# A change to a kernel

A Trainium2 kernel in raw Bass. Each change is traced through the code before it is run; then its result is given, and at the end why.

## The inputs

From the reference program:

~~~python
kernel_name = 'mk_adaln_ffn_d2_seqx_r8_1b144c'
~~~

The reference program's inputs, by name, type and shape:

~~~text
x: float32 [16, 128, 128]
cond_64: float32 [16, 64]
fside_16xSxS_0: float32 [16, 128, 128]
mask_BxS_bf1: bool [16, 128]
mask_BxS_bk0: bool [16, 128]
L0_cond_g_norm: float32 [128]
L0_cond_Wq: float32 [128, 1024]
L0_cond_Wkv: float32 [128, 128]
L0_cond_q_scale: float32 [64]
L0_cond_k_scale: float32 [64]
L0_cond_null_attn_bias: float32 [16]
L0_cond_w0: float32 [1, 128]
L0_cond_b0: float32 [128]
L0_cond_g0: float32 [128]
L0_cond_w1: float32 [128, 128]
L0_cond_b1: float32 [128]
L0_cond_g1: float32 [128]
L0_cond_w2: float32 [128, 16]
L0_cond_b2: float32 [16]
L0_cond_Wout: float32 [1024, 128]
L0_cond_g_out: float32 [128]
L0_ffn_ln1_g: float32 [128]
L0_ffn_ln1_b: float32 [128]
L0_ffn_w1: float32 [512, 128]
L0_ffn_b1: float32 [512]
L0_ffn_ln2_g: float32 [512]
L0_ffn_ln2_b: float32 [512]
L0_ffn_w2: float32 [128, 512]
L0_ffn_b2: float32 [128]
L1_cond_g_in: float32 [128]
L1_cond_null_attn_bias: float32 [16]
L1_cond_Wq: float32 [128, 1024]
L1_cond_Wkv: float32 [128, 128]
L1_cond_Wo: float32 [1024, 128]
L1_cond_g_out: float32 [128]
L1_ffn_gate_w: float32 [8, 128]
L1_ffn_gate_b: float32 [8]
L1_ffn_W1: float32 [8, 128, 512]
L1_ffn_b1: float32 [8, 512]
L1_ffn_W2: float32 [8, 512, 128]
L1_ffn_b2: float32 [8, 128]
~~~

## The kernel

This version passes the check below. Parts that the changes do not touch are left out, as marked.

~~~python
from contextlib import ExitStack
import concourse.bass as bass
from concourse import mybir
F32 = mybir.dt.float32
BF16 = mybir.dt.bfloat16
U32 = mybir.dt.uint32
I32 = mybir.dt.int32
U8 = mybir.dt.uint8
ALU = mybir.AluOpType
ACT = mybir.ActivationFunctionType
X_AXIS = mybir.AxisListType.X
P = 128
NB = 16
HEADS = 16
DH = 64
HIDDEN = 512
FB = HIDDEN // P
EXPERTS = 8
CAP = 320
TOPK = 2
# ... lines 21 to 26 left out
ROW = P + EXPERTS + 1 + TOPK
SIDES = [(0, 1, 2), (3, 4)]
PIECES = [(0, 2, 0, P, 0, 0), (2, 3, 0, DH, 0, 2 * P), (2, 3, DH, P, 1, 0), (3, TILES, 0, P, 1, DH)]
# ... lines 30 to 43 stand in the diff
MASKED = -1e20
LN_EPS = 1e-5
def build(nc, a, out):
    ctx = ExitStack()
    with ctx:
        def sb(name, shape, dt=F32):
            return ctx.enter_context(nc.sbuf_tensor(name, shape, dt))
# ... lines 51 to 61 left out
        X = sb("X", [P, NB, P])
        Y = sb("Y", [P, NB, ROW])
        ident = sb("ident", [P, P])
        ones = sb("ones", [P, P])
# ... lines 66 to 68 left out
        cols = sb("cols", [P, P])
# ... lines 70 to 72 left out
        Wo = [sb("Wo0", [P, 8, P]), sb("Wo1", [P, 8, P + EXPERTS])]
        bias = [sb("bias0", [P, BIAS_AT[-1]]), sb("bias1", [P, BIAS_AT[-1]])]
# ... lines 75 to 82 left out
        nk0 = sb("nk0", [P, 1])
        w1_raw = sb("w1_raw", [P, FB, P])
# ... lines 85 to 95 stand in the diff
        rel_w2 = sb("rel_w2", [P, HEADS])
        rel_b2 = sb("rel_b2", [HEADS, 1])
# ... lines 98 to 106 left out
        gate_rows = sb("gate_rows", [EXPERTS, P])
        gated = sb("gated", [P, EXPERTS])
# ... lines 109 to 111 left out
        stats = sb("stats", [P, NB, 6])
        mv = sb("mv", [P, NB, 2])
        ve = sb("ve", [P, NB])
        rstd = sb("rstd", [P, NB])
# ... lines 116 to 118 left out
        xn = sb("xn", [P, 2, P])
        xnT = [sb("xnT0", [P, P]), sb("xnT1", [P, P])]
        qsq = sb("qsq", [P, HEADS + 1, DH])
# ... lines 122 to 124 left out
        qn = sb("qn", [P, HEADS * DH])
# ... lines 126 to 132 left out
        psum_row = sb("psum_row", [P, UNITS, 4])
        rsum = sb("rsum", [P, UNITS, 4])
        pn = [sb(f"pn{i}", [P, 4, P]) for i in range(2)]
# ... lines 136 to 149 stand in the diff
        lsum = sb("lsum", [P, NB])
        prob = sb("prob", [P, NB, EXPERTS])
# ... lines 152 to 167 left out
        wide_buf = sb("wide_buf", [P, TOPK * NB * P])
# ... lines 169 to 172 left out
        eW2 = [sb("eW20", [P, FB, P]), sb("eW21", [P, FB, P])]
        xb = [sb(f"xb{i}", [P, TILES, ROW]) for i in range(2)]
        xbT = sb("xbT", [P, BOTH])
# ... lines 176 to 185 stand in the diff
        psO = pb("psO", [P, 512])
        psA = pb("psA", [P, 512])
        V_AT = [P + DH, P]
        KT_AT = [2 * P, P + DH]
# ... lines 190 to 197 stand in the diff
        late_in = sem("late_in")
        net_in = sem("net_in")
        ffnw_in = sem("ffnw_in")
        attw_in = sem("attw_in")
        table_in = sem("table_in")
        rel_out = sem("rel_out")
        rel_in = sem("rel_in")
        scratch_out = sem("scratch_out")
        const_done = sem("const_done")
        pool_step = sem("pool_step")
        dve_step = sem("dve_step")
        names = ["xn_ready", "xnT_psum", "xnT_ready", "kv_psum", "q_psum", "k_ready", "v_read", "v_ready", "kT_psum",
# ... lines 210 to 212 left out
                 "y_done", "kk_null", "bias_ready"]
        s = {n: sem(n) for n in names}
# ... lines 215 to 223 stand in the diff
                  "e_T_psum", "e_T", "e_h_psum", "e_h_act", "e_h_dve", "e_y_psum", "e_y_add", "e_y",
# ... lines 225 to 238 left out
        def over(eng, count, body, first=2, last=2):
            for t in range(first):
                body(t, t % 2)
            with eng.Fori(first // 2, (count - last) // 2) as k:
                body(2 * k, 0)
                body(2 * k + 1, 1)
            for t in range(count - last, count):
                body(t, t % 2)
        def held(eng, semaphore, value):
            if not (isinstance(value, int) and value <= 0):
                eng.wait_ge(semaphore, value)
        def apart(eng, *waits):
            values = [v if isinstance(v, int) else eng.to_reg(v) for _, v in waits]
            eng.wait_ge(const_done, CONSTS)
            for (semaphore, _), v in zip(waits, values):
                if not isinstance(v, int) or v > 0:
                    eng.wait_ge(semaphore, v)
        def arrived(e, i, count):
            return count * (e // 2 + 1) if isinstance(e, int) else (e - i) * (count // 2) + count
        def no(t, value):
            return isinstance(t, int) and t == value
        @block.sync
        def _(sp):
            n_rows = 0
            def row(name, r0, n=1, k=P, at_col=0):
                nonlocal n_rows
                src = a[name]
                src = at(src, src.offset, [[k, n], [1, k]])
                sp.dma_start(rows[r0:r0 + n, at_col:at_col + k], src).then_inc(rows_in, 16)
                n_rows += 1
            def spread(dst, name, k, done, offset=0):
                src = a[name]
                sp.dma_start(dst, at(src, src.offset + offset, [[0, P], [1, k]])).then_inc(done, 16)
# ... lines 272 to 277 left out
            sp.dma_start(X[:], a["x"].rearrange("b n d -> n b d")).then_inc(x_in, 16)
# ... lines 279 to 281 left out
            row("L0_ffn_ln1_b", C_LN1B)
            row("L0_ffn_ln2_g", C_LN2G, 4)
# ... lines 284 to 289 stand in the diff
                sp.dma_start(rows[C_NK:C_NK + 1, d * DH:(d + 1) * DH], c[0:1, :]).then_inc(rows_in, 16)
                row("L0_cond_q_scale", C_QS, 1, DH, d * DH)
# ... lines 292 to 308 left out
            for layer in range(2):
                wo = a["L0_cond_Wout" if layer == 0 else "L1_cond_Wo"]
                sp.dma_start(Wq[layer][:], a[f"L{layer}_cond_Wq"]).then_inc(attw_in, 16)
                sp.dma_start(Wkv[layer][:], a[f"L{layer}_cond_Wkv"]).then_inc(attw_in, 16)
                sp.dma_start(Wo[layer][:, :, 0:P], wo.rearrange("(j p) d -> p j d", p=P)).then_inc(attw_in, 16)
            for e in range(2):
                sp.dma_start(Wkk[:, e, :], a["L1_cond_Wkv"][:, 0:DH]).then_inc(attw_in, 16)
            sp.dma_start(w1_raw[:], a["L0_ffn_w1"].rearrange("(j p) d -> p j d", p=P)).then_inc(ffnw_in, 16)
            sp.dma_start(w2_raw[:], a["L0_ffn_w2"].rearrange("p (j h) -> p j h", j=FB)).then_inc(ffnw_in, 16)
            sp.wait_ge(rel_out, 17)
            for u in range(UNITS):
                for m in range(4):
                    for hh in range(2):
                        sp.dma_start(unit_bias(0, u)[QB * m:QB * (m + 1), hh, :, 1:WIDTH[u]],
# ... lines 323 to 329 stand in the diff
            spread(gate_b[:], "L1_ffn_gate_b", EXPERTS, late_in)
            spread(mb2[:].rearrange("p e d -> p (e d)"), "L1_ffn_b2", EXPERTS * P, late_in)
            sp.dma_start(gate_rows[:], a["L1_ffn_gate_w"]).then_inc(late_in, 16)
# ... lines 333 to 382 left out
        def _(pool):
            pool.memset(ident[:], 0.0).then_inc(const_done, 1)
            pool.memset(ones[:], 1.0).then_inc(const_done, 1)
            pool.memset(ones_bf[:], 1.0).then_inc(const_done, 1)
            pool.memset(half[:], -0.5).then_inc(const_done, 1)
            pool.memset(rel_tab[:], FAR).then_inc(const_done, 1)
            pool.memset(kk[0][:], 0.0).then_inc(const_done, 1)
            pool.memset(kk[1][:], 0.0).then_inc(const_done, 1)
            pool.memset(mask[0][:], 0.0).then_inc(const_done, 1)
# ... lines 392 to 398 stand in the diff
                               base=0, channel_multiplier=-1).then_inc(const_done, 1)
            pool.iota(pos_i[:], pattern=[[0, 1]], base=P - 1, channel_multiplier=-1).then_inc(const_done, 1)
            pool.iota(io_i[:], pattern=[[1, EXPERTS]], base=0, channel_multiplier=0).then_inc(const_done, 1)
            pool.iota(trash_i[:], pattern=[[0, 1]], base=SLOTS, channel_multiplier=1).then_inc(const_done, 1)
            pool.iota(tok_i[:], pattern=[[P, NB]], base=0, channel_multiplier=1).then_inc(const_done, 1)
            pool.iota(ept[:], pattern=[[0, 1]], base=TOKENS, channel_multiplier=1).then_inc(const_done, 1)
            pool.wait_ge(const_done, CONSTS)
            pool.tensor_copy(empty[:, ID_AT:ID_AT + 1].bitcast(I32), ept[:]).then_inc(scratch_out, 1)
            pool.tensor_copy(Y[:, :, ID_AT:ID_AT + 1].bitcast(I32), tok_i[:].unsqueeze(2)).then_inc(scratch_out, 1)
            def rsqrt(dst, src, k, done, count=1):
                pool.tensor_tensor(dst, src, half[:, 0:k], ALU.pow).then_inc(done, count)
# ... lines 410 to 427 left out
            def q_norm(b):
                for h, (lo, hi) in enumerate(((0, 9), (9, HEADS + 1))):
                    pool.wait_ge(s["ss_step"], 4 * b + 2 * h + 2)
                    rsqrt(qrn[:, lo:hi], qssc[:, lo:hi], hi - lo, s["rn_ready"])
            def values_set(layer, b, i):
                B = b + NB * layer
                pool.wait_ge(s["v_read"], B + 1)
                held(pool, s["out_psum"], 4 * B - 4)
                pool.tensor_tensor(vp[i][:], vs[:], vnull[:], ALU.subtract).then_inc(s["v_ready"], 1)
# ... lines 437 to 439 left out
            def input_rstd(w, n, t, i):
                apart(pool, (s[f"{w}_var"], n + 1))
                rsqrt(rstd[:, bass.ds(t, 1)], run[w][2][:, i:i + 1], 1, s[f"{w}_rstd"])
# ... lines 443 to 459 left out
            def attention(layer):
                def batch(b, i):
# ... lines 462 to 472 left out
                    if layer == 0 and not (no(b, 0) or no(b, 1) or no(b, 2)):
                        input_rstd("h", b - 3, b - 3, 1 - i)
# ... lines 475 to 487 stand in the diff
                        scatter(GROUPS[1][0] + b - NB + 2, 1)
# ... lines 489 to 491 left out
                if layer == 0:
                    input_rstd("h", NB - 1, NB - 1, 1)
# ... lines 494 to 508 stand in the diff
            def send(e, i):
# ... lines 510 to 517 left out
        def _(pe):
            pe.wait_ge(const_done, CONSTS)
# ... lines 520 to 534 left out
            def turn_ternary():
                pe.wait_ge(s["tern_ready"], 2)
                for i in range(2):
                    for j in range(FB):
                        m = pe.transpose(psT[:, i, j * P:(j + 1) * P], tern[:, i, j * P:(j + 1) * P], ident[:])
                m.then_inc(s["ternT_psum"], 1)
                pe.wait_ge(s["ffnw_ready"], 2)
            def turn_input(layer, b, i):
                B = b + NB * layer
                pe.wait_ge(s["xn_ready"], B + 1)
                held(pe, s["y_done"], B - 3)
                held(pe, s["kk_ready"], B)
                held(pe, s["v_read"], B)
                pe.transpose(psA[:, 0:P], xn[:, i, :], ident[:]).then_inc(s["xnT_psum"], 1)
# ... lines 549 to 571 left out
            def turn_keys(b, i):
                pe.wait_ge(s["k_ready"], b + 1)
                pe.transpose(psA[:, 2 * P:3 * P], kd[i][:].rearrange("p a d -> p (a d)"), ident[:]).then_inc(
                    s["kT_psum"], 1)
            def turn_queries(b):
                for h in range(2):
                    pe.wait_ge(s["qn_ready"], 2 * b + h + 1)
                    for j in range(4):
                        m = pe.transpose(psQ[:, h, j * P:(j + 1) * P], qn[:, (4 * h + j) * P:(4 * h + j + 1) * P],
                                         ident[:])
                    m.then_inc(s["qT_psum"], 1)
# ... lines 583 to 640 left out
            def attention(layer):
                def batch(b, i):
# ... lines 643 to 646 left out
                    for u in range(UNITS):
# ... lines 648 to 662 left out
                        if layer == 1 and isinstance(b, int) and b == NB - 4 and u == 3:
                            pe.wait_ge(s["q_ready"], b + NB + 2)
# ... lines 665 to 738 stand in the diff
                pe.wait_ge(s[f"e_x{i}"], arrived(e, i, 16 * len(PIECES)))
                held(pe, s["e_T"], 2 * e)
# ... lines 741 to 765 left out
        def _(act):
# ... lines 767 to 773 left out
            def ternary_T():
# ... lines 775 to 780 stand in the diff
                held(act, s["q_psum"], 2 * B - 2)
                c = C_GN0 if layer == 0 else C_GIN1
                act.activation(xnT[i][:], psA[:, 0:P], ACT.Copy, scale=cols[:, c:c + 1]).then_inc(
                    s["xnT_ready"], 1)
            def squares(b):
# ... lines 786 to 788 left out
                for h in range(2):
                    act.wait_ge(s["q_psum"], 2 * b + h + 1)
                    act.activation(qsq[:, 1 + 8 * h:9 + 8 * h, :], psQ[:, h, :].rearrange("p (h d) -> p h d", d=DH),
                                   ACT.Square).then_inc(s["sq_ready"], 1)
            def queries(layer, b, i):
                B = b + NB * layer
                held(act, s["scores_psum"], 4 * B - 4)
                for h in range(2):
# ... lines 797 to 800 left out
                    m = act.activation(qT[i][:, h].rearrange("p u m q -> p m u q"),
                                       psQ[:, h, :].rearrange("p (m u q) -> p m u q", u=UNITS, q=QB), ACT.Copy,
                                       scale=1.0 if layer == 0 else DH ** -0.5)
# ... lines 804 to 825 left out
            def attention(layer):
                def batch(b, i):
                    n = 4 * (b + NB * layer)
                    first, last = no(b, 0), no(b, NB - 1)
                    for u in range(UNITS):
# ... lines 831 to 842 left out
                        if layer == 1 and u == 1 and not last:
                            keys_T(layer, b + 1, 1 - i)
                        if layer == 1 and u == 1 and no(b, NB - 4):
# ... lines 846 to 898 stand in the diff
                act.wait_ge(s["e_T_psum"], e + 1)
                held(act, s["e_h_psum"], 8 * e)
                act.copy(xbT[:, 0:4 * P], psT[:, 0, :]).then_inc(s["e_T"], 1)
                act.copy(xbT[:, 4 * P:BOTH], psT[:, 1, 0:P]).then_inc(s["e_T"], 1)
            def hidden(e, blocks):
                for j in blocks:
                    act.wait_ge(s["e_h_psum"], 8 * e + 2 * j + 1)
                    act.activation(hm[:, j, 0:CAP], psH[j % 2][0][:, 0:CAP], ACT.Relu,
                                   bias=cols[:, bass.ds(4 * e + (C_MB1 + j), 1)]).then_inc(s["e_h_act"], 1)
            def scaled(e, i, c):
                act.wait_ge(s["e_y_add"], 2 * e + c + 1)
                for t in SIDES[c]:
                    act.activation(yb[i][:, t, :], yb[i][:, t, :], ACT.Copy,
                                   scale=tags[i][:, t, 1:2]).then_inc(s["e_y"], 1)
# ... lines 913 to 925 left out
        def _(dve):
            steps = 0
            def step(ins):
                nonlocal steps
                ins.then_inc(dve_step, 1)
                steps += 1
                dve.wait_ge(dve_step, steps)
# ... lines 933 to 970 left out
            dve.tensor_copy(cols[:, 0:N_ROWS], psA[:, 0:N_ROWS]).then_inc(s["cols_ready"], 1)
# ... lines 972 to 979 left out
            def null_keys(column):
                for i in range(2):
                    for e in range(2):
                        half_of = slice(DH * e, DH * (e + 1))
                        dve.tensor_copy(kk[i][half_of, e, 0:1], column[half_of]).then_inc(s["kk_null"], 1)
# ... lines 985 to 996 left out
            def normed(t):
                return mv[:, t, 0:1], rstd[:, bass.ds(t, 1)]
# ... lines 999 to 1008 left out
            def input_norm(layer, b, i):
                B = b + NB * layer
                held(dve, s["xnT_psum"], B - 1)
                mean, r = normed(b)
                dve.tensor_scalar(xn[:, i, :], X[:, b, :], mean, r, ALU.subtract, ALU.mult).then_inc(
                    s["xn_ready"], 1)
# ... lines 1015 to 1024 left out
            def keys_in(b, i):
                dve.wait_ge(s["kv_psum"], b + 1)
                dve.wait_ge(s["rn_ready"], 2 * b + 1)
                held(dve, s["kT_psum"], b - 1)
                k_raw = psA[:, P:P + DH].unsqueeze(1).broadcast_to([P, 2, DH])
                dve.scalar_tensor_tensor(kd[i][:], k_raw, qrn[:, 0:1], kqs[:].unsqueeze(1).broadcast_to([P, 2, DH]),
                                         ALU.mult, ALU.mult).then_inc(s["k_ready"], 1)
            def sum_squares(b, h):
                lo, hi = (0, 9) if h == 0 else (9, HEADS + 1)
                dve.wait_ge(s["sq_ready"], 2 * b + h + 1)
                dve.tensor_reduce(qss[:, lo:hi], qsq[:, lo:hi, :], X_AXIS, ALU.add).then_inc(s["ss_step"], 1)
                dve.wait_ge(s["ss_step"], 4 * b + 2 * h + 1)
                dve.tensor_scalar(qssc[:, lo:hi], qss[:, lo:hi], 1e-24, None, ALU.max).then_inc(s["ss_step"], 1)
# ... lines 1038 to 1048 left out
                dve.tensor_tensor(sc[u][:], unit_psum(u), unit_masked(i, u), ALU.add).then_inc(s["scores_ready"], 1)
# ... lines 1050 to 1074 left out
                dve.tensor_copy(Y[:, b, 0:4 * P - y0], psA[:, y0:4 * P]).then_inc(s["y_done"], 1)
            def moments(w, n, i):
                apart(dve, (s[f"{w}_stat"], 2 * n + 1))
                dve.bn_aggr(run[w][1][:, i, :], run[w][0][:, i, :]).then_inc(s[f"{w}_stat"], 1)
# ... lines 1079 to 1084 left out
            def input_stats(w, src, t, i, written):
                apart(dve, written)
                dve.bn_stats(run[w][0][:, i, :], src[:, t, 0:P]).then_inc(s[f"{w}_stat"], 1)
            def input_variance(w, t, i):
                variance(w, t, i)
                dve.tensor_copy(mv[:, t, :], run[w][1][:, i, :])
# ... lines 1091 to 1112 left out
            def attention(layer):
                def batch(b, i):
# ... lines 1115 to 1118 left out
                    for u in range(UNITS):
# ... lines 1120 to 1163 left out
                        if layer == 1 and last:
                            if u == 0:
                                route_logits(1)
                            if u == 1:
# ... lines 1168 to 1184 stand in the diff
                project_out(layer, NB - 2, 0)
                moments("o", NB - 2 + NB * layer, 0)
                divide(n - 1, 3)
                variance("o", NB - 2 + NB * layer, 0)
# ... lines 1189 to 1200 stand in the diff
                lo, hi = GROUPS[g]
# ... lines 1202 to 1206 left out
                dve.tensor_tensor(le[:, lo:hi], lg[:, lo:hi], wide(lgm[:, lo:hi], te, 2), ALU.add).then_inc(
                    s["r_le"], 1)
            def route_top(g):
# ... lines 1210 to 1212 left out
                for t in range(lo, hi):
                    ins = dve.max(top[:, t, :], le[:, t, :])
                step(ins)
                for t in range(lo, hi):
                    ins = dve.max_index(topi[:, t, :], top[:, t, :], le[:, t, :])
# ... lines 1218 to 1229 left out
            def route_slots(g, h):
# ... lines 1231 to 1234 left out
                dve.tensor_tensor(posn[:, lo:hi].rearrange("p t c e -> p (t c e)"), psQ[:, h, 0:k],
                                  oh_bf[:, lo:hi].rearrange("p t c e -> p (t c e)"), ALU.mult).then_inc(
# ... lines 1237 to 1241 left out
                step(dve.scalar_tensor_tensor(dest[:, lo:hi], dest[:, lo:hi], trash[:], keep[:, lo:hi],
                                              ALU.subtract, ALU.mult))
# ... lines 1244 to 1314 stand in the diff
            route_slots(2, 1)
# ... lines 1316 to 1372 left out
~~~

## The check

Each version is built for the chip and then run in the instruction-level simulator with its race detector on. The run must end, and the outputs must be finite and agree with the reference within bounds. A version can fail by a data race, a semaphore race, a deadlock, NaN or inf, wrong values, a read of memory that it has not written, or a refusal by the build. The simulator fills memory that was never written with NaN and refuses most reads of bytes that still belong to an earlier tile.

## Change 1, to the kernel above

~~~diff
--- before.py
+++ after.py
@@ -30,14 +30,15 @@
 SENDS = [(0, 0, P, 0), (2, DH, P, 1), (1, 0, P, 0), (3, 0, P, 1), (2, 0, DH, 0), (4, 0, P, 1)]
 GROUPS = [(0, 9), (9, 12), (12, NB)]
 QB = 32
+QUADS = NB // 4
 UNITS = P // QB
 KEYS = P + 2
 WIDTH = [QB * (u + 1) + 1 for u in range(UNITS)]
 BIAS_AT = [4 * sum(WIDTH[:u]) for u in range(UNITS + 1)]
-CONSTS = 18
-ROWS_DMAS = 16
+CONSTS = 19
+ROWS_DMAS = 17
 BCAST_DMAS = 14
-LATE_DMAS = 7
+LATE_DMAS = 6
 REL_DMAS = 8
 SCRATCH_ALL = 2 + 16 * (TOPK + TOPK * NB // 4)
 FAR = -1e30
@@ -85,11 +86,14 @@
         w2_raw = sb("w2_raw", [P, FB, P])
         w1T = sb("w1T", [P, HIDDEN])
         w2T = sb("w2T", [P, FB, P])
+        w2g = sb("w2g", [P, FB, P + 1])
+        c1 = sb("c1", [P, P])
+        c2 = sb("c2", [P, P])
+        nwm = sb("nwm", [P, 1])
         tern = sb("tern", [P, 2, HIDDEN])
         wabs = sb("wabs", [P, 2])
         wmean = sb("wmean", [P, 2])
         wscale = sb("wscale", [P, 2])
-        fb1 = sb("fb1", [P, HIDDEN])
         fb2 = sb("fb2", [P, P])
         rel_rows = sb("rel_rows", [P, 5, P])
         rel_w1 = sb("rel_w1", [P, P])
@@ -136,14 +140,14 @@
         PT = [sb(f"PT{i}", [P, 2, 2, P]) for i in range(2)]
         OT = [sb(f"OT{i}", [P, 8, UNITS, QB]) for i in range(2)]
         z = sb("z", [P, 2, HIDDEN])
-        hT = [sb("hT0", [P, P]), sb("hT1", [P, P])]
-        gn = sb("gn", [P, 2, HIDDEN])
-        gnT = [sb("gnT0", [P, FB, P]), sb("gnT1", [P, FB, P])]
-        zst = sb("zst", [P, 2, 6])
-        zmv = sb("zmv", [P, 2, 2])
-        zve = sb("zve", [P, 2])
-        zrstd = sb("zrstd", [P, 2])
-        ffo = sb("ffo", [P, P])
+        hT = sb("hT", [P, 2, HIDDEN])
+        gT1 = sb("gT1", [P, FB, HIDDEN])
+        fst = sb("fst", [P, NB, 2])
+        fms = sb("fms", [P, 4])
+        zve = sb("zve", [P, 4])
+        zrstd = sb("zrstd", [P, 4])
+        zs = sb("zs", [P, 4])
+        ffo = sb("ffo", [P, 4, P])
         lg = sb("lg", [P, NB, EXPERTS])
         lgm = sb("lgm", [P, NB])
         le = sb("le", [P, NB, EXPERTS])
@@ -176,10 +180,15 @@
         hm = sb("hm", [P, FB, BOTH])
         tags = [sb(f"tags{i}", [P, TILES + 1, 2]) for i in range(2)]
         yb = [v[:, 0:BOTH].rearrange("p (t d) -> p t d", t=TILES)
-              for v in (gn[:].rearrange("p i d -> p (i d)"), qn[:])]
+              for v in (hT[:].rearrange("p i d -> p (i d)"), qn[:])]
         masked_bias = [wide_buf[:, i * BIAS_AT[-1]:(i + 1) * BIAS_AT[-1]] for i in range(2)]
         back = wide_buf[:].rearrange("p (c t d) -> p c t d", c=TOPK, t=NB)
-        WoT = hm[:].rearrange("p j r -> p (j r)")[:, 0:8 * P].rearrange("p (j d) -> p j d", j=8)
+        WoT = qsq[:].rearrange("p h d -> p (h d)")[:, 0:8 * P].rearrange("p (j d) -> p j d", j=8)
+        xn4 = z[:].rearrange("p i (t d) -> p i t d", d=P)
+        gT = [hm[:].rearrange("p j r -> p (j r)")[:, 0:FB * HIDDEN].rearrange("p (j r) -> p j r", j=FB), gT1[:]]
+        sq = ([qn[:, j * HIDDEN:(j + 1) * HIDDEN] for j in range(2)]
+              + [wide_buf[:, 2 * BIAS_AT[-1] + j * HIDDEN:2 * BIAS_AT[-1] + (j + 1) * HIDDEN] for j in range(2)])
+        ssum = tern
         psS = pb("psS", [P, 2, 512])
         psT = pb("psT", [P, 2, 512])
         psQ = pb("psQ", [P, 2, 512])
@@ -190,8 +199,8 @@
         Y_AT = [3 * P, 3 * P - EXPERTS]
         psH = [[psQ[:, 0, :], psQ[:, 1, :]], [psO[:], psA[:]]]
         C_GN0, C_GIN1, C_LN1G, C_LN1B, C_LN2G, C_LN2B, C_MB1 = 0, 1, 2, 3, 4, 8, 12
-        C_VN, C_NK, C_QS, C_KS, C_GO1 = 44, 45, 46, 47, 48
-        N_ROWS = 49
+        C_VN, C_NK, C_QS, C_KS, C_GO1, C_FB1 = 44, 45, 46, 47, 48, 49
+        N_ROWS = 53
         rows_in = sem("rows_in")
         x_in = sem("x_in")
         bcast_in = sem("bcast_in")
@@ -215,9 +224,11 @@
         for n in ["cols_psum", "wabs_ready", "rel_s_ready", "rel_n_ready", "rel_psum", "rel_T_ready",
                   "tern_ready", "ternT_psum", "masks_ready", "setup_read", "ffnw_ready", "cols_ready"]:
             s[n] = sem(n)
-        for n in ["f_h", "f_h_psum", "f_hT", "f_z_psum", "f_z_ready", "f_gelu", "f_stat", "f_var", "f_rstd",
-                  "f_gn", "f_gnT_psum", "f_gnT", "f_o_psum", "f_o_step"]:
+        for n in ["f_h", "f_h_psum", "f_hT", "f_z_psum", "f_gelu", "f_sq", "f_add", "f_ss", "f_w2g", "f_c_psum",
+                  "f_c", "f_c2", "f_o_psum", "f_o_read", "f_var", "f_rstd", "f_x"]:
             s[n] = sem(n)
+        def f_bank(t):
+            return [psS[:, 0, :], psS[:, 1, :], psO[:], psT[:, (t // 4 + 1) % 2, :]][t % 4]
         for n in ["ln_var", "ln_rstd", "g_T_psum", "g_rows", "g_WoT", "g_psum", "g_ready", "r_le", "r_exp",
                   "r_oh", "r_pos_read", "r_pos_psum", "r_pay", "slots_out0", "slots_out1",
                   "e_w0", "e_w1", "e_x0", "e_x1",
@@ -284,6 +295,7 @@
             row("L0_ffn_ln2_b", C_LN2B, 4)
             row("L1_ffn_b1", C_MB1, 32)
             row("L1_cond_g_out", C_GO1)
+            row("L0_ffn_b1", C_FB1, 4)
             for d in range(2):
                 c = a["cond_64"]
                 sp.dma_start(rows[C_VN:C_VN + 1, d * DH:(d + 1) * DH], c[1:2, :]).then_inc(rows_in, 16)
@@ -323,7 +335,6 @@
                                      at(rel_d, (8 * hh + 2 * m) * QB * 2 * P + P - 1 - QB * u,
                                         [[2 * P - 1, QB], [QB * 2 * P, 2], [1, WIDTH[u] - 1]])).then_inc(
                                             rel_in, 16)
-            spread(fb1[:], "L0_ffn_b1", HIDDEN, late_in)
             spread(fb2[:], "L0_ffn_b2", P, late_in)
             spread(g_out[0][:], "L0_cond_g_out", P, late_in)
             spread(g_out[1][:], "L1_cond_g_out", P, late_in)
@@ -392,7 +403,8 @@
             pool.memset(mask[1][:], 0.0).then_inc(const_done, 1)
             pool.memset(empty[:], 0.0).then_inc(const_done, 1)
             pool.memset(zero_row[:], 0.0).then_inc(const_done, 1)
-            pool.wait_ge(const_done, 11)
+            pool.memset(w2g[:, :, P:P + 1], 1.0 / HIDDEN).then_inc(const_done, 1)
+            pool.wait_ge(const_done, 12)
             pool.affine_select(ident[:], ident[:], pattern=[[-1, P]], compare_op=ALU.not_equal, fill=1.0,
                                base=0, channel_multiplier=1).then_inc(const_done, 1)
             pool.affine_select(before_bf[:], ones_bf[:], pattern=[[1, P]], compare_op=ALU.is_gt, fill=0.0,
@@ -475,13 +487,6 @@
                     if layer == 1 and isinstance(b, int) and b >= NB - 3:
                         for t in range(3 * (b - NB + 3), 3 * (b - NB + 4)):
                             scatter(t, 0)
-                if layer == 0:
-                    q_norm(0)
-                    pool.wait_ge(rel_in, 16 * 32)
-                    pool.wait_ge(s["masks_ready"], 1)
-                for u in range(UNITS):
-                    mask_bias(layer, 0, u, 0)
-                values_set(layer, 0, 0)
                 over(pool, NB, batch, 4, 4 if layer else 2)
                 for b in (NB - 2, NB - 1):
                     if layer == 1:
@@ -494,15 +499,39 @@
                 else:
                     for t in range(GROUPS[1][0] + 2, GROUPS[1][1]):
                         scatter(t, 1)
+            def attention_in(layer):
+                if layer == 0:
+                    q_norm(0)
+                    pool.wait_ge(rel_in, 16 * 32)
+                    pool.wait_ge(s["masks_ready"], 1)
+                for u in range(UNITS):
+                    mask_bias(layer, 0, u, 0)
+                values_set(layer, 0, 0)
+            attention_in(0)
             attention(0)
-            def f_norm(t, i):
-                pool.wait_ge(s["f_var"], t + 1)
-                rsqrt(zrstd[:, i:i + 1], zve[:, i:i + 1], 1, s["f_rstd"])
-                if not (no(t, 0) or no(t, 1) or no(t, 2)):
-                    input_rstd("x", t - 3, t - 3, 1 - i)
-            over(pool, NB, f_norm, 4)
-            for t in range(NB - 3, NB):
-                input_rstd("x", t, t, t % 2)
+            pool.wait_ge(s["f_c2"], 1)
+            pool.wait_ge(s["xn_ready"], NB)
+            for g in range(QUADS):
+                v = X[:, 4 * g:4 * g + 4, :]
+                pool.tensor_tensor(v, v, c2[:].unsqueeze(1).broadcast_to([P, 4, P]), ALU.add).then_inc(s["f_c"], 1)
+            def f_squares(g):
+                for h in range(2):
+                    pool.wait_ge(s["f_sq"], 4 * g + 2 * h + 2)
+                    pool.tensor_tensor(sq[2 * h], sq[2 * h], sq[2 * h + 1], ALU.add).then_inc(s["f_add"], 1)
+                pool.wait_ge(s["f_add"], 2 * g + 2)
+                held(pool, s["f_o_psum"], 4 * (g - 1))
+                pool.tensor_tensor(ssum[:, g % 2, :], sq[0], sq[2], ALU.add).then_inc(s["f_ss"], 1)
+            def f_norms(g):
+                pool.wait_ge(s["f_var"], g + 1)
+                rsqrt(zrstd[:], zve[:], 4, s["f_rstd"])
+                pool.wait_ge(s["x_var"], g + 1)
+                rsqrt(rstd[:, 4 * g:4 * g + 4], ve[:, 4 * g:4 * g + 4], 4, s["x_rstd"])
+            for g in range(QUADS):
+                f_squares(g)
+                if g:
+                    f_norms(g - 1)
+            attention_in(1)
+            f_norms(QUADS - 1)
             attention(1)
             for t in range(*GROUPS[2]):
                 scatter(t, 2)
@@ -665,74 +694,105 @@
                             positions(0, 1)
                         if layer == 1 and last and u == 2:
                             positions(1, 0)
-                if layer == 0:
-                    pe.wait_ge(attw_in, 16 * 8)
-                turn_input(layer, 0, 0)
-                project_in(layer, 0, 0)
-                if layer == 0:
-                    turn_keys(0, 0)
-                    turn_queries(0)
-                turn_input(layer, 1, 1)
-                if layer == 0:
-                    turn_ternary()
                 over(pe, NB, batch, 2, 4 if layer else 2)
                 N = 4 * (NB + NB * layer)
                 project(layer, NB - 2, 0, False)
                 turn_probs(N - 2, 2)
                 values(N - 3, 1, 1)
+                if layer == 0:
+                    gate_rows_T()
                 turn_probs(N - 1, 3)
                 values(N - 2, 2, 1)
                 values(N - 1, 3, 1)
                 project(layer, NB - 1, 1, False)
+            def attention_in(layer):
+                if layer == 0:
+                    pe.wait_ge(attw_in, 16 * 8)
+                else:
+                    pe.wait_ge(s["f_gelu"], 4 * QUADS)
+                    pe.wait_ge(s["y_done"], NB)
+                turn_input(layer, 0, 0)
+                project_in(layer, 0, 0)
+                if layer == 0:
+                    turn_keys(0, 0)
+                    turn_queries(0)
+                turn_input(layer, 1, 1)
+                if layer == 0:
+                    turn_ternary()
+            def gate_rows_T():
+                pe.wait_ge(late_in, 16 * LATE_DMAS)
+                pe.wait_ge(s["scores_ready"], 4 * NB)
+                pe.transpose(psS[:, 0, 0:EXPERTS], gate_rows[:], ident[0:EXPERTS, 0:EXPERTS]).then_inc(
+                    s["g_T_psum"], 1)
+                pe.wait_ge(s["q_ready"], NB)
+                for h in range(2):
+                    for j in range(4):
+                        m = pe.transpose(psQ[:, h, j * P:(j + 1) * P], Wo[1][:, 4 * h + j, 0:P], ident[:])
+                    m.then_inc(s["g_T_psum"], 1)
+            def gate_fold():
+                pe.wait_ge(s["g_rows"], 1)
+                pe.matmul(psS[:, 1, 0:EXPERTS], ones[:], gated[:], start=True, stop=True)
+                pe.wait_ge(s["g_WoT"], 2)
+                for j in range(8):
+                    m = pe.matmul(psS[:, 1, (j + 1) * EXPERTS:(j + 2) * EXPERTS], WoT[:, j, :], gated[:],
+                                  start=True, stop=True)
+                m.then_inc(s["g_psum"], 1)
+            def down_sums():
+                pe.wait_ge(s["f_w2g"], 1)
+                for j in range(FB):
+                    pe.matmul(psO[:, 0:P], ones[:], w2g[:, j, 0:P], start=(j == 0), stop=(j == FB - 1))
+                for j in range(FB):
+                    m = pe.matmul(psO[:, P:2 * P], cols[:, C_LN2B + j:C_LN2B + j + 1].broadcast_to([P, P]),
+                                  w2T[:, j, :], start=(j == 0), stop=(j == FB - 1))
+                m.then_inc(s["f_c_psum"], 1)
+            attention_in(0)
             attention(0)
-            pe.wait_ge(late_in, 16 * LATE_DMAS)
-            pe.wait_ge(s["scores_ready"], 4 * NB)
-            pe.transpose(psS[:, 0, 0:EXPERTS], gate_rows[:], ident[0:EXPERTS, 0:EXPERTS]).then_inc(s["g_T_psum"], 1)
-            pe.wait_ge(s["q_ready"], NB)
-            for h in range(2):
-                for j in range(4):
-                    m = pe.transpose(psQ[:, h, j * P:(j + 1) * P], Wo[1][:, 4 * h + j, 0:P], ident[:])
-                m.then_inc(s["g_T_psum"], 1)
-            pe.wait_ge(s["g_rows"], 1)
-            pe.matmul(psS[:, 1, 0:EXPERTS], ones[:], gated[:], start=True, stop=True)
+            def f_turn(g):
+                pe.wait_ge(s["f_h"], 4 * g + 4)
+                held(pe, s["f_hT"], g - 1)
+                held(pe, s["f_o_read"], 4 * g - 8)
+                for t in range(4):
+                    m = pe.transpose(psT[:, g % 2, t * P:(t + 1) * P], xn4[:, g % 2, t, :], ident[:])
+                m.then_inc(s["f_h_psum"], 1)
+            def f_up(g, j):
+                pe.wait_ge(s["f_hT"], g + 1)
+                held(pe, s["f_gelu"], 4 * g + j - 1)
+                pe.matmul(psQ[:, j % 2, :], w1T[:, j * P:(j + 1) * P], hT[:, g % 2, :], start=True,
+                          stop=True).then_inc(s["f_z_psum"], 1)
+            def f_down(t):
+                g, out = t // 4, f_bank(t)
+                at_t = slice((t % 4) * P, (t % 4 + 1) * P)
+                pe.wait_ge(s["f_gelu"], 4 * g + 4)
+                held(pe, s["f_o_read"], t - 3)
+                for j in range(FB):
+                    pe.matmul(out[:, 0:P + 1], gT[g % 2][:, j, at_t], w2g[:, j, :], start=(j == 0),
+                              stop=(j == FB - 1))
+                pe.wait_ge(s["f_ss"], g + 1)
+                pe.matmul(out[:, P + 1:P + 2], ssum[:, g % 2, at_t], w2g[:, 0, P:P + 1], start=True,
+                          stop=True).then_inc(s["f_o_psum"], 1)
             pe.wait_ge(s["g_WoT"], 2)
-            for j in range(8):
-                m = pe.matmul(psS[:, 1, (j + 1) * EXPERTS:(j + 2) * EXPERTS], WoT[:, j, :], gated[:],
-                              start=True, stop=True)
-            m.then_inc(s["g_psum"], 1)
-            def f_turn(t, i):
-                pe.wait_ge(s["f_h"], t + 1)
-                held(pe, s["f_hT"], t)
-                pe.transpose(psA[:, 0:P], xn[:, i, :], ident[:]).then_inc(s["f_h_psum"], 1)
-            def f_up(t, i):
-                pe.wait_ge(s["f_hT"], t + 1)
-                held(pe, s["f_z_ready"], t - 1)
-                pe.matmul(psQ[:, i, :], hT[i][:], w1T[:], start=True, stop=True).then_inc(s["f_z_psum"], 1)
-            def f_turn_mid(t, i):
-                pe.wait_ge(s["f_gn"], t + 1)
-                held(pe, s["f_gnT"], t - 1)
+            pe.wait_ge(s["probsT_ready"], 4 * NB)
+            f_turn(0)
+            for g in range(QUADS):
                 for j in range(FB):
-                    m = pe.transpose(psT[:, i, j * P:(j + 1) * P], gn[:, i, j * P:(j + 1) * P], ident[:])
-                m.then_inc(s["f_gnT_psum"], 1)
-            def f_down(t, i):
-                pe.wait_ge(s["f_gnT"], t + 1)
-                held(pe, s["f_o_step"], 2 * t - 1)
-                for j in range(FB):
-                    m = pe.matmul(psO[:, 0:P], gnT[i][:, j, :], w2T[:, j, :], start=(j == 0),
-                                  stop=(j == FB - 1))
-                m.then_inc(s["f_o_psum"], 1)
-            def ffn(t, i):
-                early = no(t, 0) or no(t, 1)
-                f_turn(t, i)
-                if not early:
-                    f_turn_mid(t - 2, i)
-                f_up(t, i)
-                if not early:
-                    f_down(t - 2, i)
-            over(pe, NB, ffn, 4)
-            for t in (NB - 2, NB - 1):
-                f_turn_mid(t, t % 2)
-                f_down(t, t % 2)
+                    f_up(g, j)
+                    if g == 0 and j == 0:
+                        pe.wait_ge(s["out_ready"], 4 * NB)
+                        down_sums()
+                    if g == 0 and j == 1:
+                        gate_fold()
+                    if g == 1 and j == 1:
+                        pe.wait_ge(s["g_ready"], 1)
+                        pe.wait_ge(s["f_c2"], 1)
+                    if j == 3 and g < QUADS - 1:
+                        f_turn(g + 1)
+                    if g and j:
+                        f_down(4 * (g - 1) + j - 1)
+                if g:
+                    f_down(4 * g - 1)
+            attention_in(1)
+            for t in range(NB - 4, NB):
+                f_down(t)
             attention(1)
             positions(2, 1)
             def turn_rows(e, i):
@@ -775,6 +835,18 @@
                 act.wait_ge(s["ternT_psum"], 1)
                 act.copy(w1T[:], psT[:, 0, :]).then_inc(s["ffnw_ready"], 1)
                 act.copy(w2T[:].rearrange("p j d -> p (j d)"), psT[:, 1, :]).then_inc(s["ffnw_ready"], 1)
+            def down_scaled():
+                act.wait_ge(s["ffnw_ready"], 2)
+                for j in range(FB):
+                    m = act.activation(w2g[:, j, 0:P], w2T[:, j, :], ACT.Copy,
+                                       scale=cols[:, C_LN2G + j:C_LN2G + j + 1])
+                m.then_inc(s["f_w2g"], 1)
+            def gate_WoT():
+                act.wait_ge(s["ss_step"], 4 * NB)
+                for h in range(2):
+                    act.wait_ge(s["g_T_psum"], h + 2)
+                    act.copy(WoT[:, 4 * h:4 * h + 4, :].rearrange("p j d -> p (j d)"), psQ[:, h, :]).then_inc(
+                        s["g_WoT"], 1)
             def input_T(layer, b, i):
                 B = b + NB * layer
                 act.wait_ge(s["xnT_psum"], B + 1)
@@ -846,53 +918,52 @@
                             route_exp(0)
                         if layer == 1 and u == 1 and last:
                             route_exp(1)
-                if layer == 0:
-                    act.wait_ge(s["cols_ready"], 1)
-                input_T(layer, 0, 0)
-                if layer == 0:
-                    squares(0)
-                keys_T(layer, 0, 0)
-                queries(layer, 0, 0)
-                input_T(layer, 1, 1)
-                if layer == 0:
-                    ternary_T()
                 over(act, NB, batch, 2, 4 if layer else 2)
                 N = 4 * (NB + NB * layer)
                 weights_T(N - 2, 2)
+                if layer == 0:
+                    down_scaled()
+                    gate_WoT()
                 weights_T(N - 1, 3)
             def route_exp(g):
                 lo, hi = GROUPS[g]
                 act.wait_ge(s["r_le"], g + 1)
                 act.activation(le[:, lo:hi], le[:, lo:hi], ACT.Exp).then_inc(s["r_exp"], 1)
+            def attention_in(layer):
+                if layer == 0:
+                    act.wait_ge(s["cols_ready"], 1)
+                input_T(layer, 0, 0)
+                if layer == 0:
+                    squares(0)
+                keys_T(layer, 0, 0)
+                queries(layer, 0, 0)
+                input_T(layer, 1, 1)
+                if layer == 0:
+                    ternary_T()
+            attention_in(0)
             attention(0)
-            for h in range(2):
-                act.wait_ge(s["g_T_psum"], h + 2)
-                act.copy(WoT[:, 4 * h:4 * h + 4, :].rearrange("p j d -> p (j d)"), psQ[:, h, :]).then_inc(
-                    s["g_WoT"], 1)
-            def f_in(t, i):
-                act.wait_ge(s["f_h_psum"], t + 1)
-                held(act, s["f_z_psum"], t - 1)
-                act.activation(hT[i][:], psA[:, 0:P], ACT.Identity, scale=cols[:, C_LN1G:C_LN1G + 1],
+            def f_in(g):
+                act.wait_ge(s["f_h_psum"], g + 1)
+                held(act, s["f_z_psum"], 4 * (g - 1))
+                act.activation(hT[:, g % 2, :], psT[:, g % 2, :], ACT.Identity, scale=cols[:, C_LN1G:C_LN1G + 1],
                                bias=cols[:, C_LN1B:C_LN1B + 1]).then_inc(s["f_hT"], 1)
-            def f_mid(t, i):
-                act.wait_ge(s["f_gnT_psum"], t + 1)
-                held(act, s["f_o_psum"], t - 1)
+            def f_gelu(g, j):
+                act.wait_ge(s["f_z_psum"], 4 * g + j + 1)
+                held(act, s["f_o_psum"], 4 * (g - 1))
+                act.activation(gT[g % 2][:, j, :], psQ[:, j % 2, :], ACT.Gelu, scale=wmean[:, 0:1],
+                               bias=cols[:, C_FB1 + j:C_FB1 + j + 1]).then_inc(s["f_gelu"], 1)
+            def f_square(g, j):
+                act.wait_ge(s["f_gelu"], 4 * g + j + 1)
+                held(act, s["f_ss"], g)
+                act.activation(sq[j], gT[g % 2][:, j, :], ACT.Square).then_inc(s["f_sq"], 1)
+            f_in(0)
+            for g in range(QUADS):
                 for j in range(FB):
-                    m = act.activation(gnT[i][:, j, :], psT[:, i, j * P:(j + 1) * P], ACT.Identity,
-                                       scale=cols[:, C_LN2G + j:C_LN2G + j + 1],
-                                       bias=cols[:, C_LN2B + j:C_LN2B + j + 1])
-                m.then_inc(s["f_gnT"], 1)
-            def f_gelu(t, i):
-                act.wait_ge(s["f_z_ready"], t + 1)
-                act.activation(z[:, i, :], z[:, i, :], ACT.Gelu).then_inc(s["f_gelu"], 1)
-            def ffn(t, i):
-                f_in(t, i)
-                if not (no(t, 0) or no(t, 1)):
-                    f_mid(t - 2, i)
-                f_gelu(t, i)
-            over(act, NB, ffn, 4)
-            f_mid(NB - 2, 0)
-            f_mid(NB - 1, 1)
+                    f_gelu(g, j)
+                    f_square(g, j)
+                if g < QUADS - 1:
+                    f_in(g + 1)
+            attention_in(1)
             attention(1)
             route_exp(2)
             def rows_T(e):
@@ -1168,17 +1239,6 @@
                                 route_top(1)
                             if u == 3:
                                 route_slots(1, 0)
-                input_norm(layer, 0, 0)
-                input_norm(layer, 1, 1)
-                if layer == 0:
-                    ternary()
-                values_in(layer, 0, 0)
-                if layer == 0:
-                    sum_squares(0, 0)
-                    sum_squares(0, 1)
-                    keys_in(0, 0)
-                    queries_norm(0, 0)
-                    queries_norm(0, 1)
                 over(dve, NB, batch, 4, 4 if layer else 2)
                 n = 4 * (NB + NB * layer)
                 output_norm(layer, NB - 3, 1)
@@ -1189,12 +1249,39 @@
                 outputs(layer, n - 3, NB - 1, 1, 1)
                 outputs(layer, n - 2, NB - 1, 2, 1)
                 outputs(layer, n - 1, NB - 1, 3, 1)
+                if layer == 0:
+                    f_norm_in(0)
+                    gate_rows_in()
+                    f_norm_in(1)
                 output_norm(layer, NB - 2, 0)
                 project_out(layer, NB - 1, 1)
                 moments("o", NB - 1 + NB * layer, 1)
                 variance("o", NB - 1 + NB * layer, 1)
                 output_norm(layer, NB - 1, 1)
                 dve.wait_ge(s["n_step"], 2 * NB * (layer + 1))
+            def attention_in(layer):
+                input_norm(layer, 0, 0)
+                input_norm(layer, 1, 1)
+                if layer == 0:
+                    ternary()
+                values_in(layer, 0, 0)
+                if layer == 0:
+                    sum_squares(0, 0)
+                    sum_squares(0, 1)
+                    keys_in(0, 0)
+                    queries_norm(0, 0)
+                    queries_norm(0, 1)
+            def f_norm_in(g):
+                dve.wait_ge(s["h_rstd"], 4 * g + 4)
+                held(dve, s["f_h_psum"], g - 1)
+                for t in range(4 * g, 4 * g + 4):
+                    mean, r = normed(t)
+                    dve.tensor_scalar(xn4[:, g % 2, t % 4, :], Y[:, t, 0:P], mean, r, ALU.subtract,
+                                      ALU.mult).then_inc(s["f_h"], 1)
+            def gate_rows_in():
+                dve.wait_ge(s["g_T_psum"], 1)
+                dve.tensor_scalar(gated[:], psS[:, 0, 0:EXPERTS], cols[:, C_GO1:C_GO1 + 1], None, ALU.mult).then_inc(
+                    s["g_rows"], 1)
             def wide(v, shape, axis):
                 return v.unsqueeze(axis).broadcast_to(shape)
             def route_logits(g):
@@ -1244,71 +1331,49 @@
                 dve.tensor_scalar(dest_u[:, lo:hi], dest[:, lo:hi], trash[:], None, ALU.add).then_inc(s["r_pay"], 1)
                 dve.tensor_tensor(Y[:, lo:hi, WGT_AT:WGT_AT + TOPK], share[:, lo:hi], keep[:, lo:hi],
                                   ALU.mult).then_inc(s["r_pay"], 1)
+            attention_in(0)
             attention(0)
-            dve.wait_ge(s["g_T_psum"], 1)
-            dve.tensor_scalar(gated[:], psS[:, 0, 0:EXPERTS], cols[:, C_GO1:C_GO1 + 1], None, ALU.mult).then_inc(
-                s["g_rows"], 1)
-            dve.wait_ge(s["h_rstd"], NB)
-            def f_norm_in(t, i):
-                held(dve, s["f_h_psum"], t - 1)
-                mean, r = normed(t)
-                dve.tensor_scalar(xn[:, i, :], Y[:, t, 0:P], mean, r, ALU.subtract, ALU.mult).then_inc(s["f_h"], 1)
-            def f_hidden(t, i):
-                dve.wait_ge(s["f_z_psum"], t + 1)
-                dve.scalar_tensor_tensor(z[:, i, :], psQ[:, i, :], wmean[:, 0:1], fb1[:], ALU.mult,
-                                         ALU.add).then_inc(s["f_z_ready"], 1)
-            def f_stats(t, i):
-                dve.wait_ge(s["f_gelu"], t + 1)
-                dve.bn_stats(zst[:, i, :], z[:, i, :]).then_inc(s["f_stat"], 1)
-            def f_norm_mid(t, i):
-                dve.wait_ge(s["f_rstd"], t + 1)
-                held(dve, s["f_gnT_psum"], t - 1)
-                dve.tensor_scalar(gn[:, i, :], z[:, i, :], zmv[:, i, 0:1], zrstd[:, i:i + 1], ALU.subtract,
-                                  ALU.mult).then_inc(s["f_gn"], 1)
-            def f_out(t, i):
-                dve.wait_ge(s["f_o_psum"], t + 1)
-                dve.scalar_tensor_tensor(ffo[:], psO[:, 0:P], wmean[:, 1:2], fb2[:], ALU.mult,
-                                         ALU.add).then_inc(s["f_o_step"], 1)
-                dve.wait_ge(s["f_o_step"], 2 * t + 1)
-                dve.tensor_tensor(X[:, t, :], X[:, t, :], ffo[:], ALU.add).then_inc(s["f_o_step"], 1)
-            def f_aggr(t, i):
-                apart(dve, (s["f_stat"], 2 * t + 1))
-                dve.bn_aggr(zmv[:, i, :], zst[:, i, :]).then_inc(s["f_stat"], 1)
-            def f_variance(t, i):
-                dve.wait_ge(s["f_stat"], 2 * t + 2)
-                dve.tensor_scalar(zve[:, i:i + 1], zmv[:, i, 1:2], LN_EPS, None, ALU.add).then_inc(s["f_var"], 1)
-            def ffn(t, i):
-                out_now = not (no(t, 0) or no(t, 1) or no(t, 2))
-                if not no(t, 0):
-                    f_norm_mid(t - 1, 1 - i)
-                f_hidden(t, i)
-                if out_now:
-                    f_out(t - 3, 1 - i)
-                if not no(t, NB - 1):
-                    f_norm_in(t + 1, 1 - i)
-                f_stats(t, i)
-                if out_now:
-                    input_stats("x", X, t - 3, 1 - i, (s["f_o_step"], 2 * t - 4))
-                f_aggr(t, i)
-                if out_now:
-                    moments("x", t - 3, 1 - i)
-                f_variance(t, i)
-                if out_now:
-                    input_variance("x", t - 3, 1 - i)
-            f_norm_in(0, 0)
-            over(dve, NB, ffn, 4)
-            f_norm_mid(NB - 1, 1)
-            for t in range(NB - 3, NB):
-                f_out(t, t % 2)
-                input_stats("x", X, t, t % 2, (s["f_o_step"], 2 * t + 2))
-                moments("x", t, t % 2)
-                input_variance("x", t, t % 2)
-            dve.wait_ge(s["x_rstd"], NB)
-            null_keys(cols[:, C_NK:C_NK + 1])
+            dve.wait_ge(s["f_c_psum"], 1)
+            dve.tensor_copy(c1[:], psO[:, 0:P]).then_inc(s["f_c2"], 1)
+            dve.scalar_tensor_tensor(c2[:], psO[:, P:2 * P], wmean[:, 1:2], fb2[:], ALU.mult, ALU.add)
+            step(dve.tensor_scalar(nwm[:], wmean[:, 1:2], -1.0, None, ALU.mult))
             dve.wait_ge(s["g_psum"], 1)
             dve.tensor_copy(gate_sum[:], psS[:, 1, 0:EXPERTS])
             dve.tensor_copy(Wo[1][:, :, P:P + EXPERTS], psS[:, 1, EXPERTS:9 * EXPERTS].rearrange(
                 "p (j e) -> p j e", e=EXPERTS)).then_inc(s["g_ready"], 1)
+            def f_out(g):
+                quad = slice(4 * g, 4 * g + 4)
+                for t in range(4 * g, 4 * g + 4):
+                    dve.wait_ge(s["f_o_psum"], t + 1)
+                    step(dve.tensor_copy(fst[:, t, :], f_bank(t)[:, P:P + 2]))
+                    dve.scalar_tensor_tensor(ffo[:, t % 4, :], c1[:], fst[:, t, 0:1], f_bank(t)[:, 0:P], ALU.mult,
+                                             ALU.subtract).then_inc(s["f_o_read"], 1)
+                step(dve.tensor_tensor(fms[:], fst[:, quad, 0], fst[:, quad, 0], ALU.mult))
+                dve.scalar_tensor_tensor(zve[:], fst[:, quad, 1], LN_EPS, fms[:], ALU.add, ALU.subtract).then_inc(
+                    s["f_var"], 1)
+                dve.wait_ge(s["f_rstd"], g + 1)
+                step(dve.tensor_scalar(zs[:], zrstd[:], nwm[:], None, ALU.mult))
+                dve.wait_ge(s["f_c"], g + 1)
+                for t in range(4 * g, 4 * g + 4):
+                    dve.scalar_tensor_tensor(X[:, t, :], ffo[:, t % 4, :], zs[:, t % 4:t % 4 + 1], X[:, t, :],
+                                             ALU.mult, ALU.add).then_inc(s["f_x"], 1)
+                for t in range(4 * g, 4 * g + 4):
+                    dve.wait_ge(s["f_x"], t + 1)
+                    ins = dve.bn_stats(stats[:, t, :], X[:, t, :])
+                step(ins)
+                for t in range(4 * g, 4 * g + 4):
+                    ins = dve.bn_aggr(mv[:, t, :], stats[:, t, :])
+                step(ins)
+                dve.tensor_scalar(ve[:, quad], mv[:, quad, 1], LN_EPS, None, ALU.add).then_inc(s["x_var"], 1)
+            for g in range(QUADS - 1):
+                if g + 2 < QUADS:
+                    f_norm_in(g + 2)
+                f_out(g)
+            null_keys(cols[:, C_NK:C_NK + 1])
+            dve.wait_ge(s["x_rstd"], 1)
+            attention_in(1)
+            f_out(QUADS - 1)
+            dve.wait_ge(s["x_rstd"], QUADS)
             attention(1)
             route_logits(2)
             route_top(2)
~~~

### Trace

1. Hunks in order.
- Constants: `QUADS`=4, `CONSTS` 19, `ROWS_DMAS` 17, `LATE_DMAS` 6.
- Buffers: `w2g`, `c1`, `c2`, `nwm`, `hT`, `gT1`, `ffo` and others are new. `fb1`, `gn`, `gnT` go.
- Aliases: `yb[0]` on `hT`, `WoT` on `qsq`, `xn4` on `z`, `gT[0]` on `hm`, `sq` on `qn` and `wide_buf`, `ssum` on `tern`.
- Columns: `C_FB1`=49, `N_ROWS`=53.
- Semaphores: new `f_*` names, and the `f_bank` function over psS, psO and psT.
- sync: one row DMA added, the `fb1` spread removed.
- Pool: a `w2g` memset, `attention_in`, the add of `c2` to X, `f_squares`, `f_norms`.
- PE: gate work regrouped, `down_sums`, FFN in groups of four tiles.
- ACT: `down_scaled`, `gate_WoT`, `f_gelu`, `f_square`.
- DVE: `f_norm_in` by quad, copies of `c1` and `c2`, `f_out` by quad.

2. Counts. The new `pool.memset(w2g[:, :, P:P + 1], ...)` makes twelve early memsets, so `wait_ge(const_done, 12)` and 19 agree. `row("L0_ffn_b1", C_FB1, 4)` is one more DMA on `rows_in` (16 to 17), and the lost `spread(fb1...)` takes `late_in` from 7 to 6. Rows 49 to 52 give `N_ROWS` 53. These agree.

3. Does `sq` overrun `wide_buf`? `WIDTH` is 33, 65, 97, 129, sum 324, so `BIAS_AT[-1]` is 1296. Two masked-bias halves take 2592 floats, and two `sq` slices reach 3616 of 2*16*128 = 4096. The masked bias for layer 1 lies below 2592. `hm` holds 4*640 = 2560 floats if `BOTH` is `TILES`*128 with five tiles (`SIDES` names tiles 0 to 4); `gT[0]` needs 2048.

4. Is the algebra right? `ffo` is c1*mean - G and `zs` is rstd*(-wmean), so the product is wmean*rstd*(G - mean*c1). `c1` is the column sum of `w2g` through `ones`. `c2` is the LN2 bias through `w2T`, scaled by `wmean`, plus `fb2`. The mean column has 1/512 weights, and the `ssum` matmul uses the same column for the mean square. Variance is mean square minus `fms` plus eps. The values fit if every operand is ready.

5. PSUM in the FFN. For t = 0..3 `f_bank` gives psS0, psS1, psO and psT1; for t = 7 psT0; for t = 11 psT1. `f_turn(1)` fills psT1, and `f_up(1, 0)` waits `f_hT` 2, so ACT has read it before `f_down(3)`. `f_turn(3)` writes psT1 again and holds `f_o_read` 4, which covers DVE's read of tile 3. `f_down(t)` holds `f_o_read` t-3, one more than reuse at distance four requires. In one bank the second group writes column P+1 after the first group has ended, so clearing written bits there destroys no open sum.

6. Do the waits form a cycle? PE at g=1, j=1 waits `g_ready` 1 and `f_c2` 1. DVE reaches those after `f_norm_in(0)`, `f_norm_in(1)` and the end of layer 0, with `f_c_psum` and `g_psum` raised by PE at g=0. `f_out(0)` waits `f_rstd` 1; Pool raises it after `f_squares(1)`, whose hold is `f_o_psum` 0. `f_squares(2)` holds `f_o_psum` 4, which `f_down(3)` supplies at the end of g=1 once `f_ss` is 1. The last quad `f_down(12..15)` follows `attention_in(1)`, which on DVE needs only `x_rstd` 1. No cycle appears in the printed lines; the bodies of `values_in`, `mask_bias` and others are left out.

7. The pair of setup results on DVE. The lines are `dve.tensor_copy(c1[:], psO[:, 0:P]).then_inc(s["f_c2"], 1)`, then `dve.scalar_tensor_tensor(c2[:], psO[:, P:2 * P], wmean[:, 1:2], fb2[:], ALU.mult, ALU.add)`, which carries no increment, then `step(...)` on `nwm`. Who consumes `c2`? Pool does: `pool.wait_ge(s["f_c2"], 1)`, `pool.wait_ge(s["xn_ready"], NB)`, then `pool.tensor_tensor(v, v, c2[:]...broadcast..., ALU.add)`.

8. What does `f_c2` at 1 prove? Only that the copy of `c1` has completed. The write of `c2` is the next DVE instruction. `xn_ready` at 16 comes from layer 0 `input_norm`, long before. No other Pool wait stands between. The Trainium skill's architecture page states that engines run in parallel and order only through semaphores, so the DVE write of `c2` and Pool's read at g=0 are unordered.

9. Could something else close it? The `step` on `nwm` waits on `dve_step` inside DVE, and Pool does not wait on `dve_step`. Pool's later waits, `f_sq` and `f_var`, come after the four adds. The add of `c2` is Pool's first FFN work, so Pool is likely already parked on `f_c2` when the `c1` copy ends. It then starts while DVE begins `c2`. `c2` has no earlier write in the printed lines, so the bytes read may also be NaN.

10. The same semaphore on PE: psO is rewritten by `f_down(2)`, and `f_c2` alone would leave DVE's read of psO[:, P:2P] open. There PE also waits `g_ready`, raised by a DVE copy after the `nwm` step, and that is later in DVE's FIFO. PE is therefore much better covered than Pool.

11. Other new reads. `sq` is overwritten at group g only after `held(act, s["f_ss"], g)`. The second `zrstd` write follows `f_var` 2, which DVE raises after `step` on `zs` for quad 0. X written by Pool is read by DVE after `f_c` g+1. `w2g` columns 0..127 come from `down_scaled`; `down_sums` waits `f_w2g`, and `f_down` follows it on PE. `ve` is rewritten after the `f_rstd` of the next group, and `f_norms` on Pool issues the earlier `x_rstd` read before that; the wait chain there is thin, because the next `f_rstd` increments ahead of its own `x_rstd` but after the previous one was issued.

12. Weighing. Step 8 holds on every schedule: the increment that Pool waits on belongs to `c1`, while Pool reads `c2`. NaN or an unwritten read may accompany it, but the root and most direct report is an unordered write and read of `c2` between DVE and Pool. The forecast is failure by data race.

Verdict before the run: it fails with a data race (chance of passing: 4 in 100).

### Result

The version failed with a data race.

~~~text
RaceCondition: Single-core race (core 0)
READ(c2) without proper synchronization with prior op WRITE(c2) which is DVE instruction #719, but this READ is only synchronized with DVE instructions through #718.
Prior Instruction I-5693 : DVE TensorScalarPtr out=[dt.float32@c2_set:[[128, 128], [1, 128]]] in=[dt.float32@psO_set+128:[[512, 128], [1, 128]], dt.float32@wmean_set+1:[[2, 128], [1, 1]], dt.float32@fb2_set:[[128, 128], [1, 128]]] op0=AluOpType.mult reverse0=False op1=AluOpType.add reverse1=False apply_transpose=False is_tensor_scalar_addr=False is_scalar_tensor_tensor=True is_tensor_tensor_scan=False negate_second_output=False 
Current Instruction I-666 :  PL TensorTensor wait:S[xn_ready]>=16 out=[dt.float32@X_set:[[2048, 128], [1, 512]]] in=[dt.float32@X_set:[[2048, 128], [1, 512]], dt.float32@c2_set:[[128, 128], [0, 4], [1, 128]]] op=AluOpType.add  update:S[f_c]++1
~~~

## Trying a fix

Step 8 found it: the message's WRITE(c2), DVE #719, is the increment-free `scalar_tensor_tensor`; #718 is the `c1` copy that raises `f_c2`; the READ is Pool's first add. Moving that one increment onto #719 keeps every wait at 1.

~~~diff
--- before.py
+++ after.py
@@ -1335,6 +1335,7 @@
             attention(0)
             dve.wait_ge(s["f_c_psum"], 1)
-            dve.tensor_copy(c1[:], psO[:, 0:P]).then_inc(s["f_c2"], 1)
-            dve.scalar_tensor_tensor(c2[:], psO[:, P:2 * P], wmean[:, 1:2], fb2[:], ALU.mult, ALU.add)
+            dve.tensor_copy(c1[:], psO[:, 0:P])
+            dve.scalar_tensor_tensor(c2[:], psO[:, P:2 * P], wmean[:, 1:2], fb2[:], ALU.mult, ALU.add).then_inc(
+                s["f_c2"], 1)
             step(dve.tensor_scalar(nwm[:], wmean[:, 1:2], -1.0, None, ALU.mult))
             dve.wait_ge(s["g_psum"], 1)
~~~

Pool and PE still wait for a count of 1, now raised once `c2` is written and both reads of psO are over. `c1` is read only on DVE, after the later `step` waits of `nwm` and `fst`, so it needs no increment of its own. No count or space total changes, and no new cycle arises. The remaining risk is a second fault hidden behind the first, likely in lines left out. Chance of passing: 88 in 100.

The patched version failed with a data race.

~~~text
PsumBankConflict: PSUM bank conflict (core 0): PE WRITE(psS) and the earlier DVE READ(psS) both use PSUM bank 0, partitions 0-31, and nothing orders them: the earlier instruction is DVE instruction #811 and engine PE is only synchronized with DVE instructions through #809. Two engines may not access one 2048-byte PSUM bank within the same 32-partition quadrant at the same time, reads included and whether or not their bytes overlap (here partitions 0-127 on DVE and 0-127 on PE): the bank is one single-ported RAM per partition and the hardware does not arbitrate. On trn2 the NEFF runs to completion and NRT reports TRAINIUM_NC_ERROR_TYPE_PSUM_COLLISION (NRT_EXEC_COMPLETED_WITH_ERR, code 1004), a colliding read can return corrupted data and a colliding Activation or DVE write is mostly dropped; measured for every pairing of a PE write, an Activation read or write and a DVE read or write in one block, clean across quadrants and across banks. Order the two with a semaphore wait, or put them on different banks. (neuron-cc's scheduler fences such pairs, in a pass concourse does not run; Tile
~~~

### A second try, on top of the first

The first fault is gone: the run passes the `c2` add and shows another. The message, cut at its end, names DVE #811 reading psS bank 0 and PE ordered through #809. Counting on from #719 without waits, `f_out(0)` to `f_out(2)` with two `f_norm_in` calls end at #802, `null_keys` at #806 and two `input_norm` calls at #808. With one instruction in the left-out `values_in`, #811 is likely tile 12's `ffo` read of `f_bank(12)`, psS bank 0. `turn_input` held `v_read` 17; `f_down(15)` held `f_o_read` only 12. The change moved `f_out(QUADS - 1)` beside PE's `attention(1)`, whose left-out scores likely write psS. Tiles 13 to 15 leave psS bank 1, psO and psT open alike, so one wait before `attention(1)` must cover all sixteen reads.

~~~diff
--- before.py
+++ after.py
@@ -794,4 +794,5 @@
             for t in range(NB - 4, NB):
                 f_down(t)
+            pe.wait_ge(s["f_o_read"], NB)
             attention(1)
             positions(2, 1)
~~~

`f_o_read` reaches 16 when tile 15's bank has been read, and each earlier bank read, the `fst` copies included, precedes it on DVE. DVE needs only `f_o_psum` 16 for this, which PE raises before the new wait, and `attention_in(1)`, which PE has already served, so no cycle is seen. No count or space total changes. A third fault in left-out lines remains possible. Chance of passing: 86 in 100.

The patched version passed the check.

The run confirms the pair of repairs: neither race is reported, though nothing was run on a chip. Both faults are cured. "must cover all sixteen reads" is not shown: psS needs `f_o_read` 14, tiles 12 and 13, and later psO and psT writes likely wait for DVE results that follow `f_out(QUADS - 1)`. So 16 likely orders more than the reported fault needs. The psS writer and `values_in` were guessed from left-out lines.

## Why change 1 failed

For `c2` the deciding rule is from the Trainium skill's architecture page: engines run in parallel and are ordered only through semaphores. Before the change there was no such pair: DVE itself read `fb2` and added the FFN output to X. A chip could be harmed too: Pool may start its add while DVE still writes `c2` and read old bytes. That outcome was not run.

The second fault goes by the Trainium skill's PSUM page: two engines may not access one bank in the same quadrant at the same time, reads included. Before the change every `f_out` came before DVE's layer 1 `input_norm`, so the wait on `xn_ready` in PE's `turn_input` ordered all the FFN reads ahead of layer 1. The change puts `f_out(QUADS - 1)` after `attention_in(1)`, and that wait no longer covers it.

The trace in hindsight. Steps 7 and 8 decided the first fault.

Step 5 is false in "one more than reuse at distance four requires". For t % 4 below 3, `f_down(t)` reuses the bank of tile t-4 (the psT halves alternate); reading tiles 0 to t-4 takes t-3 increments, so `f_o_read` t-3 is exactly enough.

Step 11 is false in "`ve` is rewritten after the `f_rstd` of the next group". `ve[:, quad]` is a separate four columns for each quad, so no quad rewrites another's, and the "thin" chain has no hazard there.

Step 1 calls `hT` and `ffo` new; both existed: `ffo` changes shape, and the two `hT` tiles become one. Step 6 is too strong in "needs only `x_rstd` 1": `input_norm` also holds `xnT_psum`, a count that layer 0 has already reached, and the body of `values_in` is left out.

Step 5 stopped at the FFN's own bank reuse and did not ask whether PE's `attention(1)` rewrites banks that DVE still has to read for the last quad. The second run reported a PE write of psS against such a read, behind the first race; that the writer lies in `attention(1)` is inferred.

Step 9's NaN stays open: no run reported one.

To carry over. When one semaphore announces several results written back to back on an engine, check that the increment sits on the last result another engine reads or on a later compute instruction or drain of that engine, and name the instruction whose completion each waited value proves. When a change moves the last reads of a PSUM bank past a phase boundary, check that the next access of another engine to that bank and quadrant, read or write, waits for them.
